# A change to a kernel

A Trainium2 kernel in raw Bass. Each change is traced through the code before it is run; then its result is given, and at the end why.

## The inputs

From the reference program:

~~~python
kernel_name = 'mk_seq_postln_d1_jaxref_r8_ddb7d6'
~~~

The reference program's inputs, by name, type and shape:

~~~text
L0_attn_x: float32 [2, 1024, 128]
L0_attn_norm_m_w: float32 [128]
L0_attn_in_proj_w: float32 [512, 128]
L0_attn_conv_w: float32 [256, 1, 4]
L0_attn_conv_b: float32 [256]
L0_attn_x_proj_w: float32 [33, 256]
L0_attn_dt_w: float32 [256, 1]
L0_attn_dt_b: float32 [256]
L0_attn_A_log: float32 [256, 16]
L0_attn_D_skip: float32 [256]
L0_attn_out_proj_w: float32 [128, 256]
L0_attn_norm_attn_w: float32 [128]
L0_attn_q_w: float32 [128, 128]
L0_attn_k_w: float32 [64, 128]
L0_attn_v_w: float32 [64, 128]
L0_attn_o_w: float32 [128, 128]
L0_attn_norm_ffn_w: float32 [128]
L0_attn_gate_w: float32 [341, 128]
L0_attn_up_w: float32 [341, 128]
L0_attn_down_w: float32 [128, 341]
L0_ffn_w1: float32 [128, 512]
L0_ffn_b1: float32 [512]
L0_ffn_w2: float32 [512, 128]
L0_ffn_b2: float32 [128]
~~~

## The kernel

This version passes the check below.

~~~python
import concourse.bass as bass
from concourse import mybir
from contextlib import ExitStack
BATCH, SEQ, D = 2, 1024, 128
DI, NSTATE, DCONV = 256, 16, 4
HEADS, KV, HD = 4, 2, 32
FFN, MLP = 341, 512
CT = 512
NC = SEQ // CT
NH = DI // 128
NS, DS = 4, 32
NG, DG = NSTATE // NS, DI // DS
QT = SEQ // 128
FM = [128, 128, FFN - 256]
MM = MLP // 128
EPS_RMS, EPS_LN = 1e-6, 1e-5
W_COLS = {"in": 512, "xp": 2 * 33, "out": 256, "q": 128, "k": 64, "v": 64, "o": 128, "gate": FFN,
          "up": FFN, "down": 384, "w1": 512, "w2": 512, "nm": 1, "na": 1, "nf": 1, "cb": 2, "dtw": 2,
          "dtb": 2, "dsk": 2, "b1": 4, "alog": 32}
C_COLS = {"ident": 128, "center": 128, "mean": 128, "selD": 128, "selB": 128, "selC": 128, "sum": 32,
          "mask": 128, "ones": 128}
def offsets(cols):
    at, out = 0, {}
    for name, n in cols.items():
        out[name] = (at, n)
        at += n
    return out, at
W_AT, W_ALL = offsets(W_COLS)
C_AT, C_ALL = offsets(C_COLS)
SIGNALS = {
    "square_ready": 8, "meansq_ready": 8, "log_ready": 8, "rstd_ready": 8, "xn_ready": 2,
    "inproj_ready": 8, "tanh_ready": 8, "gated_ready": 8,
    "xproj_ready": 2, "bc_ready": 2, "dtpre_ready": 4, "abs_ready": 2, "expabs_ready": 2, "log1p_ready": 2,
    "u_ready": 2, "resid_ready": 2, "relulog_ready": 2, "delta_ready": 2, "du_ready": 2,
    "rep_ready": 16, "b_stored": 8, "c_stored": 8,
    "drep_ready": 16, "durep_ready": 16, "decay_ready": 64, "drive_ready": 64, "state_ready": 64,
    "hc_ready": 64, "carry_ready": 32, "hc_summed": 64, "yskip_ready": 4, "y_ready": 4,
    "outproj_ready": 2, "h1_ready": 2, "xn2_ready": 2, "qk_ready": 2, "v_ready": 2, "qk_stored": 2, "v_stored": 2,
    "scores_ready": 32, "max_ready": 32, "probs_ready": 32, "rden_ready": 32, "probsn_ready": 32,
    "pt_ready": 36, "pt_even_stored": 18, "pt_odd_stored": 18, "pv_ready": 36, "attn_stored": 8,
    "oproj_ready": 2, "h2_ready": 2, "xn3_ready": 2,
    "gateup_ready": 6, "gtanh_ready": 6, "gsilu_ready": 6, "swiglu_ready": 6,
    "down_ready": 2, "h3_ready": 2, "sum_ready": 2, "centered_ready": 2, "ln1_ready": 2,
    "mlp_ready": 8, "gelu_ready": 8, "mlpout_ready": 2, "stats_ready": 8, "meanvar_ready": 8,
    "logvar_ready": 1, "rstd2_ready": 1, "out_ready": 1,
}
def build(nc, x, wts, cst, convw, b2, out):
    fp32, bf16 = mybir.dt.float32, mybir.dt.bfloat16
    ALU, ACT, AX = mybir.AluOpType, mybir.ActivationFunctionType, mybir.AxisListType
    LN_EXP = "natural_log_exp_and_others"
    ctx = ExitStack()
    with ctx:
        def sb(name, shape, dt=fp32):
            return ctx.enter_context(nc.sbuf_tensor(name, shape, dt))
        def sem(name):
            return ctx.enter_context(nc.semaphore(name))
        w_sb = sb("w_sb", [128, W_ALL])
        c_sb = sb("c_sb", [128, C_ALL])
        def W(name, a=0, b=None):
            at, n = W_AT[name]
            return w_sb[:, at + a:at + (n if b is None else b)]
        def C(name):
            at, n = C_AT[name]
            return c_sb[:, at:at + n]
        b2_sb = sb("b2_sb", [1, D])
        win_sb = sb("win_sb", [128, 2 * DI])
        wconv_sb = sb("wconv_sb", [128, DCONV, DI])
        wbc_sb = sb("wbc_sb", [128, NH, 4, 32])
        wdt_sb = sb("wdt_sb", [128, NH, 128])
        wout_sb = sb("wout_sb", [128, NH, D])
        wq_sb = sb("wq_sb", [128, D])
        wk_sb = sb("wk_sb", [128, HEADS, HD])
        wv_sb = sb("wv_sb", [128, KV * HD])
        wgate_sb = sb("wgate_sb", [128, FFN])
        wup_sb = sb("wup_sb", [128, FFN])
        wdown_sb = sb("wdown_sb", [128, 3, D])
        a_sb = sb("a_sb", [128, DG * NG])
        cbh_sb = sb("cbh_sb", [128, NH])
        dskh_sb = sb("dskh_sb", [128, NH])
        identb = sb("identb", [128, 128], bf16)
        maskb = sb("maskb", [128, 128], bf16)
        eps_sb = sb("eps_sb", [128, 2])
        x_sb = sb("x_sb", [128, SEQ])
        sq_sb = sb("sq_sb", [128, NC, CT])
        log_sb = sb("log_sb", [128, NC, CT])
        rstd_sb = sb("rstd_sb", [128, NC, CT])
        xn_sb = sb("xn_sb", [128, DCONV - 1 + SEQ])
        xs_sb = sb("xs_sb", [128, NC, NH, CT])
        zs_sb = sb("zs_sb", [128, NC, NH, CT])
        bc_sb = sb("bc_sb", [128, NC, CT])
        dt_sb = sb("dt_sb", [128, NC, NH, CT])
        e_sb = sb("e_sb", [128, NC, NH, CT])
        l_sb = sb("l_sb", [128, NC, NH, CT])
        delta_sb = sb("delta_sb", [128, NC, NH, CT])
        du_sb = sb("du_sb", [128, NC, NH, CT])
        brep_sb = sb("brep_sb", [128, NC, NG, CT])
        crep_sb = sb("crep_sb", [128, NC, NG, CT])
        NDEC, NDRV, NST, NHC = 6, 4, 4, 4
        decay_sb = sb("decay_sb", [128, NDEC, CT])
        drive_sb = sb("drive_sb", [128, NDRV, CT])
        state_sb = sb("state_sb", [128, NST, CT])
        hc_sb = sb("hc_sb", [128, NHC, CT])
        carry_sb = sb("carry_sb", [128, DG * NG])
        y_sb = dt_sb
        convw_sb = decay_sb[:, 0:2, :].rearrange("p a t -> p (a t)").rearrange("p (j d) -> p j d", j=DCONV)
        v_sb, th_sb = drive_sb, state_sb
        u_sb, r_sb = hc_sb[:, 0:2, :], hc_sb[:, 2:4, :]
        pt_sb = decay_sb[:, 0:2, :]
        out_sb = decay_sb[:, 2:4, :].rearrange("p a t -> p (a t)").rearrange("p (t d) -> p t d", t=QT)
        h1_sb = zs_sb[:, 0, :, :].rearrange("p a t -> p (a t)")
        xn2_sb = e_sb[:, 0, :, :].rearrange("p a t -> p (a t)")
        q_sb = e_sb[:, 1, :, :].rearrange("p a t -> p (a t)")
        k_sb = l_sb[:, 0, :, :].rearrange("p a t -> p (a t)")
        vt_sb = sb("vt_sb", [128, QT, KV * HD])
        probs_sb = [brep_sb[:, :, :, :].rearrange("p c g t -> p (c g t)"),
                    crep_sb[:, :, :, :].rearrange("p c g t -> p (c g t)")]
        negmax_sb = sb("negmax_sb", [128, QT * HEADS])
        den_sb = sb("den_sb", [128, QT * HEADS])
        rden_sb = sb("rden_sb", [128, QT * HEADS])
        attn_sb = l_sb[:, 1, :, :].rearrange("p a t -> p (a t)")
        h2_sb = du_sb[:, 0, :, :].rearrange("p a t -> p (a t)")
        swi_sb = brep_sb[:, :, 0:3, :]
        s_sb = delta_sb[:, 0, :, :]
        ln1_sb = delta_sb[:, 1, :, :]
        gelu_sb = crep_sb
        stats_sb = sb("stats_sb", [128, QT, 6])
        mv_sb = sb("mv_sb", [128, QT, 2])
        lv_sb = sb("lv_sb", [128, QT])
        spare_sb = sb("spare_sb", [128, 1])
        rs2_sb = sb("rs2_sb", [128, QT])
        ps = ctx.enter_context(nc.psum_tensor("ps", [128, 8 * CT], fp32))
        def bank(k, a=0, b=CT, rows=slice(0, 128)):
            return ps[rows, k * CT + a:k * CT + b]
        loaded = sem("loaded")
        x_loaded = sem("x_loaded")
        out_stored = sem("out_stored")
        setup_dve = sem("setup_dve")
        setup_act = sem("setup_act")
        setup_pool = sem("setup_pool")
        S = {name: sem(name) for name in SIGNALS}
        def turns(b):
            def wait(eng, name, k):
                eng.wait_ge(S[name], b * SIGNALS[name] + k)
            return wait
        block = ctx.enter_context(nc.Block())
        N_SETUP_DVE = 17
        @block.sync
        def _(sp):
            sp.dma_start(c_sb[:, :], cst).then_inc(loaded, 16)
            sp.dma_start(w_sb[:, :], wts).then_inc(loaded, 16)
            sp.dma_start(convw_sb[:, :, :].rearrange("p j d -> p (j d)"),
                         convw.to_broadcast([128, DCONV * DI])).then_inc(loaded, 16)
            sp.dma_start(b2_sb[:, :], b2).then_inc(loaded, 16)
            with sp.Fori(0, BATCH) as b:
                wait = turns(b)
                wait(sp, "sum_ready", 0)
                sp.dma_start(x_sb[:, :], x[:, bass.ds(b * SEQ, SEQ)]).then_inc(x_loaded, 16)
                wait(sp, "out_ready", 1)
                sp.dma_start(out[:, bass.ds(b * QT, QT), :], out_sb[:, :, :]).then_inc(out_stored, 16)
            sp.wait_ge(out_stored, 16 * BATCH)
        @block.gpsimd
        def _(pool):
            nc.gpsimd.memset(xn_sb[:, 0:DCONV - 1], 0.0)
            nc.gpsimd.memset(eps_sb[:, 0:1], EPS_RMS)
            nc.gpsimd.memset(eps_sb[:, 1:2], EPS_LN).then_inc(setup_pool, 1)
            with pool.Fori(0, BATCH) as b:
                wait = turns(b)
                for c in range(NC):
                    wait(pool, "delta_ready", c + 1)
                    nc.gpsimd.tensor_tensor(du_sb[:, c, :, :], delta_sb[:, c, :, :], xs_sb[:, c, :, :],
                                            ALU.mult).then_inc(S["du_ready"], 1)
                for i in range(64):
                    c, ng = i // 32, (i // 2) % 4
                    wait(pool, "state_ready", i + 1)
                    if ng == 0 and i % 32 == 0:
                        wait(pool, "c_stored", 4 * c + 4)
                    if i >= NHC:
                        wait(pool, "hc_summed", i - NHC + 1)
                    nc.gpsimd.tensor_tensor(hc_sb[:, i % NHC, :], state_sb[:, i % NST, :], crep_sb[:, c, ng, :],
                                            ALU.mult).then_inc(S["hc_ready"], 1)
        @block.scalar
        def _(act):
            act.wait_ge(loaded, 64)
            act.preload_act_table_set(LN_EXP)
            nc.scalar.activation(a_sb[:, :], W("alog"), ACT.Exp).then_inc(setup_act, 1)
            act.wait_ge(setup_pool, 1)
            def squares(src, k):
                nc.scalar.activation(sq_sb[:, k % 2, :], src, ACT.Square).then_inc(S["square_ready"], 1)
            def rstd(wait, k, eps):
                wait(act, "meansq_ready", k + 1)
                nc.scalar.activation(log_sb[:, k % 2, :], bank(6 + k % 2), ACT.Ln,
                                     bias=eps_sb[:, eps:eps + 1]).then_inc(S["log_ready"], 1)
                wait(act, "log_ready", k + 1)
                nc.scalar.activation(rstd_sb[:, k % 2, :], log_sb[:, k % 2, :], ACT.Exp,
                                     scale=-0.5).then_inc(S["rstd_ready"], 1)
            with act.Fori(0, BATCH) as b:
                wait = turns(b)
                act.preload_act_table_set(LN_EXP)
                act.wait_ge(x_loaded, 16 * b + 16)
                for c in range(NC):
                    squares(x_sb[:, c * CT:(c + 1) * CT], c)
                for c in range(NC):
                    rstd(wait, c, 0)
                act.preload_act_table_set("exp_and_others")
                act.wait_ge(setup_dve, N_SETUP_DVE)
                for u in range(8):
                    half = u % 2
                    wait(act, "inproj_ready", u + 1)
                    if u >= 4:
                        wait(act, "gated_ready", u - 3)
                    if u % 4 < 2:
                        nc.scalar.activation(v_sb[:, u % 4, :], bank(u % 4), ACT.Identity,
                                             bias=W("cb", half, half + 1))
                        nc.scalar.activation(th_sb[:, u % 4, :], bank(u % 4), ACT.Tanh, scale=0.5,
                                             bias=cbh_sb[:, half:half + 1]).then_inc(S["tanh_ready"], 1)
                    else:
                        nc.scalar.activation(th_sb[:, u % 4, :], bank(u % 4), ACT.Tanh,
                                             scale=0.5).then_inc(S["tanh_ready"], 1)
                act.preload_act_table_set(LN_EXP)
                for c in range(NC):
                    wait(act, "xproj_ready", c + 1)
                    nc.scalar.activation(bc_sb[:, c, :], bank(6), ACT.Copy).then_inc(S["bc_ready"], 1)
                    wait(act, "dtpre_ready", 2 * c + 2)
                    nc.scalar.activation(l_sb[:, c, :, :], dt_sb[:, c, :, :], ACT.Abs).then_inc(S["abs_ready"], 1)
                    for g in range(NG):
                        wait(act, "rep_ready", 8 * c + g + 1)
                        nc.scalar.activation(brep_sb[:, c, g, :], bank(g), ACT.Copy).then_inc(S["b_stored"], 1)
                    wait(act, "abs_ready", c + 1)
                    nc.scalar.activation(e_sb[:, c, :, :], l_sb[:, c, :, :], ACT.Exp,
                                         scale=-1.0).then_inc(S["expabs_ready"], 1)
                    wait(act, "expabs_ready", c + 1)
                    nc.scalar.activation(l_sb[:, c, :, :], e_sb[:, c, :, :], ACT.Ln,
                                         bias=C("ones")[:, 0:1]).then_inc(S["log1p_ready"], 1)
                for i in range(64):
                    s, pr = i % 2, (i // 8) % 4
                    ng = (i // 2) % 4
                    if ng == 0:
                        wait(act, "drep_ready", 2 * (i // 8) + s + 1)
                    if i >= NDEC:
                        wait(act, "state_ready", i - NDEC + 1)
                    col = (2 * pr + s) * NG + ng
                    nc.scalar.activation(decay_sb[:, i % NDEC, :], bank(s), ACT.Exp,
                                         scale=a_sb[:, col:col + 1]).then_inc(S["decay_ready"], 1)
                for c in range(NC):
                    wait(act, "h1_ready", c + 1)
                    squares(h1_sb[:, c * CT:(c + 1) * CT], 2 + c)
                    rstd(wait, 2 + c, 0)
                for c in range(NC):
                    wait(act, "qk_ready", c + 1)
                    nc.scalar.activation(q_sb[:, c * CT:(c + 1) * CT], bank(2 * c), ACT.Copy)
                    nc.scalar.activation(k_sb[:, c * CT:(c + 1) * CT], bank(2 * c + 1),
                                         ACT.Copy).then_inc(S["qk_stored"], 1)
                def transposed(t):
                    wait(act, "pt_ready", t + 1)
                    if t >= 2:
                        wait(act, "pv_ready", t - 1)
                    nc.scalar.activation(pt_sb[:, t % 2, :], bank(4 + t % 2),
                                         ACT.Copy).then_inc(S["pt_even_stored"], 1)
                for i in range(QT + 1):
                    for h in range(HEADS):
                        if i < QT:
                            n = i * HEADS + h
                            K = (i + 1) * 128
                            wait(act, "max_ready", n + 1)
                            nc.scalar.activation(probs_sb[i % 2][:, h * SEQ:h * SEQ + K],
                                                 ps[:, (h % 2) * 2 * CT:(h % 2) * 2 * CT + K], ACT.Exp,
                                                 bias=negmax_sb[:, n:n + 1],
                                                 accum_out=den_sb[:, n:n + 1]).then_inc(S["probs_ready"], 1)
                        for t in tiles_of(i - 1, h):
                            if t % 2 == 0:
                                transposed(t)
                    if i >= 1:
                        wait(act, "pv_ready", first_tile(i))
                        nc.scalar.activation(attn_sb[:, (i - 1) * 128:i * 128],
                                             bank(6 + (i - 1) % 2, 0, 128),
                                             ACT.Copy).then_inc(S["attn_stored"], 1)
                for c in range(NC):
                    wait(act, "h2_ready", c + 1)
                    squares(h2_sb[:, c * CT:(c + 1) * CT], 4 + c)
                    rstd(wait, 4 + c, 0)
                act.preload_act_table_set("exp_and_others")
                for u in range(6):
                    rows = slice(0, FM[u % 3])
                    wait(act, "gateup_ready", u + 1)
                    if u >= 4:
                        wait(act, "gsilu_ready", u - 3)
                    nc.scalar.activation(th_sb[rows, u % 4, :], bank(2 * (u % 2), rows=rows), ACT.Tanh,
                                         scale=0.5).then_inc(S["gtanh_ready"], 1)
                act.preload_act_table_set(LN_EXP)
                for c in range(NC):
                    wait(act, "centered_ready", c + 1)
                    squares(bank(4 + c), 6 + c)
                for c in range(NC):
                    rstd(wait, 6 + c, 1)
                for u in range(8):
                    m = u % MM
                    wait(act, "mlp_ready", u + 1)
                    nc.scalar.activation(gelu_sb[:, u // MM, m, :], bank(u % 4), ACT.Gelu,
                                         bias=W("b1", m, m + 1)).then_inc(S["gelu_ready"], 1)
                act.preload_act_table_set(LN_EXP)
                wait(act, "meanvar_ready", 8)
                nc.scalar.activation(lv_sb[:, :], mv_sb[:, :, 1], ACT.Ln,
                                     bias=eps_sb[:, 1:2]).then_inc(S["logvar_ready"], 1)
                wait(act, "logvar_ready", 1)
                nc.scalar.activation(rs2_sb[:, :], lv_sb[:, :], ACT.Exp,
                                     scale=-0.5).then_inc(S["rstd2_ready"], 1)
        @block.vector
        def _(dve):
            dve.wait_ge(loaded, 64)
            n_setup = [0]
            def done(ins):
                n_setup[0] += 1
                ins.then_inc(setup_dve, 1)
            done(nc.vector.tensor_scalar(win_sb[:, :], W("in"), W("nm"), None, ALU.mult))
            done(nc.vector.tensor_scalar(wbc_sb[:, :, :, :],
                                         W("xp").rearrange("p (h n) -> p h n", h=NH)[:, :, 0:32]
                                         .rearrange("p h (a n) -> p h a n", a=1).to_broadcast([128, NH, 4, 32]),
                                         0.5, None, ALU.mult))
            for h in range(NH):
                done(nc.vector.tensor_scalar(wdt_sb[:, h, :], W("xp", 33 * h + 32, 33 * h + 33)
                                             .to_broadcast([128, 128]), 0.5, None, ALU.mult))
            done(nc.vector.tensor_scalar(wout_sb[:, :, :].rearrange("p h n -> p (h n)"), W("out"), 0.5, None,
                                         ALU.mult))
            done(nc.vector.tensor_scalar(wq_sb[:, :], W("q"), W("na"), float(HD) ** -0.5, ALU.mult, ALU.mult))
            done(nc.vector.tensor_scalar(wk_sb[:, :, :].rearrange("p (k r) d -> p k r d", k=KV),
                                         W("k").rearrange("p (k a d) -> p k a d", k=KV, a=1)
                                         .to_broadcast([128, KV, HEADS // KV, HD]),
                                         W("na"), None, ALU.mult))
            done(nc.vector.tensor_scalar(wv_sb[:, :], W("v"), W("na"), None, ALU.mult))
            done(nc.vector.tensor_scalar(wgate_sb[:, :], W("gate"), W("nf"), None, ALU.mult))
            done(nc.vector.tensor_scalar(wup_sb[:, :], W("up"), W("nf"), None, ALU.mult))
            done(nc.vector.tensor_scalar(wdown_sb[:, :, :].rearrange("p h n -> p (h n)"), W("down"), 0.5, None,
                                         ALU.mult))
            done(nc.vector.tensor_scalar(cbh_sb[:, :], W("cb"), 0.5, None, ALU.mult))
            done(nc.vector.tensor_scalar(dskh_sb[:, :], W("dsk"), 0.5, None, ALU.mult))
            done(nc.vector.tensor_copy(identb[:, :], C("ident")))
            done(nc.vector.tensor_copy(maskb[:, :], C("mask")))
            dve.wait_ge(setup_act, 1)
            done(nc.vector.tensor_scalar(a_sb[:, :], a_sb[:, :], -1.0, None, ALU.mult))
            dve.wait_ge(setup_dve, n_setup[0])
            for j in range(DCONV):
                last = nc.vector.tensor_tensor(wconv_sb[:, j, :], win_sb[:, 0:DI], convw_sb[:, j, :], ALU.mult)
            done(last)
            assert n_setup[0] == N_SETUP_DVE
            dve.wait_ge(setup_pool, 1)
            with dve.Fori(0, BATCH) as b:
                wait = turns(b)
                dve.wait_ge(x_loaded, 16 * b + 16)
                for c in range(NC):
                    wait(dve, "rstd_ready", c + 1)
                    nc.vector.tensor_tensor(xn_sb[:, DCONV - 1 + c * CT:DCONV - 1 + (c + 1) * CT],
                                            x_sb[:, c * CT:(c + 1) * CT], rstd_sb[:, c, :],
                                            ALU.mult).then_inc(S["xn_ready"], 1)
                for u in range(8):
                    c, half = u // 4, u % 2
                    wait(dve, "tanh_ready", u + 1)
                    src = v_sb[:, u % 4, :] if u % 4 < 2 else bank(u % 4)
                    dst = xs_sb if u % 4 < 2 else zs_sb
                    nc.vector.scalar_tensor_tensor(out=dst[:, c, half, :], in0=th_sb[:, u % 4, :], scalar=1.0, in1=src,
                                                   op0=ALU.add, op1=ALU.mult).then_inc(S["gated_ready"], 1)
                for c in range(NC):
                    wait(dve, "xproj_ready", c + 1)
                    for h in range(NH):
                        nc.vector.tensor_scalar(dt_sb[:, c, h, :], bank(7), W("dtw", h, h + 1), W("dtb", h, h + 1),
                                                ALU.mult, ALU.add).then_inc(S["dtpre_ready"], 1)
                    for g in range(NG):
                        wait(dve, "rep_ready", 8 * c + 4 + g + 1)
                        nc.vector.tensor_copy(crep_sb[:, c, g, :], bank(g)).then_inc(S["c_stored"], 1)
                    wait(dve, "expabs_ready", c + 1)
                    nc.vector.tensor_scalar(u_sb[:, :, :], e_sb[:, c, :, :], 1.0, None,
                                            ALU.add).then_inc(S["u_ready"], 1)
                    wait(dve, "u_ready", c + 1)
                    nc.vector.scalar_tensor_tensor(out=r_sb[:, :, :], in0=u_sb[:, :, :], scalar=-1.0,
                                                   in1=e_sb[:, c, :, :], op0=ALU.add,
                                                   op1=ALU.subtract).then_inc(S["resid_ready"], 1)
                    wait(dve, "log1p_ready", c + 1)
                    nc.vector.scalar_tensor_tensor(out=delta_sb[:, c, :, :], in0=dt_sb[:, c, :, :], scalar=0.0,
                                                   in1=l_sb[:, c, :, :], op0=ALU.max,
                                                   op1=ALU.add).then_inc(S["relulog_ready"], 1)
                    wait(dve, "relulog_ready", c + 1)
                    nc.vector.tensor_tensor(delta_sb[:, c, :, :], delta_sb[:, c, :, :], r_sb[:, :, :],
                                            ALU.subtract).then_inc(S["delta_ready"], 1)
                def drive(i):
                    c, s, ng = i // 32, i % 2, (i // 2) % 4
                    if ng == 0:
                        wait(dve, "durep_ready", 2 * (i // 8) + s + 1)
                    if i % 32 == 0:
                        wait(dve, "b_stored", 4 * c + 4)
                    if i >= NDRV:
                        wait(dve, "state_ready", i - NDRV + 1)
                    nc.vector.tensor_tensor(drive_sb[:, i % NDRV, :], bank(2 + s), brep_sb[:, c, ng, :],
                                            ALU.mult).then_inc(S["drive_ready"], 1)
                def finish_y(k):
                    c, h = k // NH, k % NH
                    wait(dve, "hc_summed", 16 * (k + 1))
                    nc.vector.scalar_tensor_tensor(out=y_sb[:, c, h, :], in0=xs_sb[:, c, h, :],
                                                   scalar=dskh_sb[:, h:h + 1], in1=bank(4 + h), op0=ALU.mult,
                                                   op1=ALU.add).then_inc(S["yskip_ready"], 1)
                    wait(dve, "yskip_ready", k + 1)
                    nc.vector.tensor_tensor(y_sb[:, c, h, :], y_sb[:, c, h, :], zs_sb[:, c, h, :],
                                            ALU.mult).then_inc(S["y_ready"], 1)
                drive(0)
                drive(1)
                for i in range(64):
                    c, tile = i // 32, i % 32
                    if i + 2 < 64:
                        drive(i + 2)
                    wait(dve, "decay_ready", i + 1)
                    wait(dve, "drive_ready", i + 1)
                    if i >= NST:
                        wait(dve, "hc_ready", i - NST + 1)
                    if c:
                        wait(dve, "carry_ready", tile + 1)
                    nc.vector.tensor_tensor_scan(state_sb[:, i % NST, :], decay_sb[:, i % NDEC, :],
                                                 drive_sb[:, i % NDRV, :], carry_sb[:, tile:tile + 1] if c else 0.0,
                                                 ALU.mult, ALU.add).then_inc(S["state_ready"], 1)
                    if c == 0:
                        wait(dve, "state_ready", i + 1)
                        nc.vector.tensor_copy(carry_sb[:, tile:tile + 1],
                                              state_sb[:, i % NST, CT - 1:CT]).then_inc(S["carry_ready"], 1)
                    if i % 16 == 5 and i > 16:
                        finish_y(i // 16 - 1)
                finish_y(3)
                for c in range(NC):
                    wait(dve, "outproj_ready", c + 1)
                    nc.vector.tensor_tensor(h1_sb[:, c * CT:(c + 1) * CT], x_sb[:, c * CT:(c + 1) * CT], bank(c),
                                            ALU.add).then_inc(S["h1_ready"], 1)
                for c in range(NC):
                    wait(dve, "rstd_ready", 2 + c + 1)
                    nc.vector.tensor_tensor(xn2_sb[:, c * CT:(c + 1) * CT], h1_sb[:, c * CT:(c + 1) * CT],
                                            rstd_sb[:, c, :], ALU.mult).then_inc(S["xn2_ready"], 1)
                for c in range(NC):
                    wait(dve, "v_ready", c + 1)
                    nc.vector.tensor_copy(vt_sb[:, 4 * c:4 * c + 4, :].rearrange("p a n -> p (a n)"),
                                          bank(4 + c, 0, 256)).then_inc(S["v_stored"], 1)
                def transposed(t):
                    wait(dve, "pt_ready", t + 1)
                    if t >= 2:
                        wait(dve, "pv_ready", t - 1)
                    nc.vector.tensor_copy(pt_sb[:, t % 2, :], bank(4 + t % 2)).then_inc(S["pt_odd_stored"], 1)
                for i in range(QT + 1):
                    for h in range(HEADS + 1):
                        if i < QT and h < HEADS:
                            n = i * HEADS + h
                            K = (i + 1) * 128
                            wait(dve, "scores_ready", n + 1)
                            nc.vector.tensor_reduce(negmax_sb[:, n:n + 1],
                                                    ps[:, (h % 2) * 2 * CT:(h % 2) * 2 * CT + K], AX.X, ALU.max,
                                                    negate=True).then_inc(S["max_ready"], 1)
                        if h < HEADS:
                            for t in tiles_of(i - 1, h):
                                if t % 2:
                                    transposed(t)
                        if i < QT and h >= 1:
                            n = i * HEADS + h - 1
                            K = (i + 1) * 128
                            wait(dve, "probs_ready", n + 1)
                            nc.vector.reciprocal(rden_sb[:, n:n + 1], den_sb[:, n:n + 1]).then_inc(S["rden_ready"], 1)
                            wait(dve, "rden_ready", n + 1)
                            p = probs_sb[i % 2][:, (h - 1) * SEQ:(h - 1) * SEQ + K]
                            nc.vector.tensor_scalar(p, p, rden_sb[:, n:n + 1], None,
                                                    ALU.mult).then_inc(S["probsn_ready"], 1)
                for c in range(NC):
                    wait(dve, "oproj_ready", c + 1)
                    nc.vector.tensor_tensor(h2_sb[:, c * CT:(c + 1) * CT], h1_sb[:, c * CT:(c + 1) * CT], bank(c),
                                            ALU.add).then_inc(S["h2_ready"], 1)
                for c in range(NC):
                    wait(dve, "rstd_ready", 4 + c + 1)
                    nc.vector.tensor_tensor(xn2_sb[:, c * CT:(c + 1) * CT], h2_sb[:, c * CT:(c + 1) * CT],
                                            rstd_sb[:, c, :], ALU.mult).then_inc(S["xn3_ready"], 1)
                for u in range(6):
                    c, m = u // 3, u % 3
                    rows = slice(0, FM[m])
                    wait(dve, "gtanh_ready", u + 1)
                    nc.vector.scalar_tensor_tensor(out=v_sb[rows, u % 4, :], in0=th_sb[rows, u % 4, :], scalar=1.0,
                                                   in1=bank(2 * (u % 2), rows=rows), op0=ALU.add,
                                                   op1=ALU.mult).then_inc(S["gsilu_ready"], 1)
                    wait(dve, "gsilu_ready", u + 1)
                    nc.vector.tensor_tensor(swi_sb[rows, c, m, :], v_sb[rows, u % 4, :],
                                            bank(2 * (u % 2) + 1, rows=rows), ALU.mult).then_inc(S["swiglu_ready"], 1)
                for c in range(NC):
                    wait(dve, "down_ready", c + 1)
                    nc.vector.tensor_tensor(s_sb[:, c, :], h2_sb[:, c * CT:(c + 1) * CT], bank(6 + c),
                                            ALU.add).then_inc(S["h3_ready"], 1)
                    wait(dve, "h3_ready", c + 1)
                    nc.vector.tensor_tensor(s_sb[:, c, :], s_sb[:, c, :], x_sb[:, c * CT:(c + 1) * CT],
                                            ALU.add).then_inc(S["sum_ready"], 1)
                for c in range(NC):
                    wait(dve, "rstd_ready", 6 + c + 1)
                    nc.vector.tensor_tensor(ln1_sb[:, c, :], rstd_sb[:, c, :], bank(4 + c),
                                            ALU.mult).then_inc(S["ln1_ready"], 1)
                for t in range(QT):
                    wait(dve, "mlpout_ready", t // 4 + 1)
                    nc.vector.bn_stats(stats_sb[:, t, :], bank(6 + t // 4, (t % 4) * 128, (t % 4) * 128 + 128)
                                       ).then_inc(S["stats_ready"], 1)
                wait(dve, "stats_ready", QT)
                nc.vector.memset(spare_sb[:, :], 0.0)
                for t in range(QT):
                    nc.vector.bn_aggr(mv_sb[:, t, :], stats_sb[:, t, :]).then_inc(S["meanvar_ready"], 1)
                wait(dve, "rstd2_ready", 1)
                wait(dve, "meanvar_ready", 8)
                dve.wait_ge(out_stored, 16 * b)
                for t in range(QT):
                    last = nc.vector.tensor_scalar(out_sb[:, t, :],
                                                   bank(6 + t // 4, (t % 4) * 128, (t % 4) * 128 + 128),
                                                   mv_sb[:, t, 0:1], rs2_sb[:, t:t + 1], ALU.subtract, ALU.mult)
                last.then_inc(S["out_ready"], 1)
        @block.tensor
        def _(pe):
            mm = nc.tensor.matmul
            def meansq(wait, k):
                wait(pe, "square_ready", k + 1)
                mm(bank(6 + k % 2), C("mean"), sq_sb[:, k % 2, :], start=True,
                   stop=True).then_inc(S["meansq_ready"], 1)
            pe.wait_ge(loaded, 64)
            pe.wait_ge(setup_dve, N_SETUP_DVE)
            with pe.Fori(0, BATCH) as b:
                wait = turns(b)
                for c in range(NC):
                    meansq(wait, c)
                for u in range(8):
                    c, half = u // 4, u % 2
                    wait(pe, "xn_ready", c + 1)
                    if u >= 4:
                        wait(pe, "gated_ready", u - 3)
                    if u % 4 < 2:
                        for j in range(DCONV):
                            last = mm(bank(u % 4), wconv_sb[:, j, half * 128:(half + 1) * 128],
                                      xn_sb[:, c * CT + j:c * CT + j + CT], start=(j == 0), stop=(j == DCONV - 1))
                    else:
                        last = mm(bank(u % 4), win_sb[:, DI + half * 128:DI + (half + 1) * 128],
                                  xn_sb[:, DCONV - 1 + c * CT:DCONV - 1 + (c + 1) * CT], start=True, stop=True)
                    last.then_inc(S["inproj_ready"], 1)
                for c in range(NC):
                    wait(pe, "gated_ready", 4 * c + 2)
                    if c:
                        wait(pe, "bc_ready", c)
                        wait(pe, "dtpre_ready", 2 * c)
                    for h in range(NH):
                        mm(bank(6), wbc_sb[:, h, :, :].rearrange("p a n -> p (a n)"), xs_sb[:, c, h, :],
                           start=(h == 0), stop=(h == NH - 1))
                    for h in range(NH):
                        last = mm(bank(7), wdt_sb[:, h, :], xs_sb[:, c, h, :], start=(h == 0), stop=(h == NH - 1))
                    last.then_inc(S["xproj_ready"], 1)
                    wait(pe, "bc_ready", c + 1)
                    for g in range(NG):
                        if c:
                            wait(pe, "c_stored", 4 * (c - 1) + g + 1)
                        else:
                            wait(pe, "gated_ready", 5 + g)
                        mm(bank(g), C("selB")[32 * g:32 * g + 32, :], bc_sb[32 * g:32 * g + 32, c, :], start=True,
                           stop=True).then_inc(S["rep_ready"], 1)
                    for g in range(NG):
                        wait(pe, "b_stored", 4 * c + g + 1)
                        mm(bank(g), C("selC")[32 * g:32 * g + 32, :], bc_sb[32 * g:32 * g + 32, c, :], start=True,
                           stop=True).then_inc(S["rep_ready"], 1)
                def spread(p):
                    c = p // 4
                    for s in range(2):
                        dg = 2 * (p % 4) + s
                        h, j = dg // 4, dg % 4
                        rows = slice(32 * j, 32 * j + 32)
                        if p == 0:
                            wait(pe, "c_stored", 8)
                            wait(pe, "du_ready", 1)
                        else:
                            wait(pe, "drive_ready", 8 * p - 1 + s)
                        if p == 4 and s == 0:
                            wait(pe, "du_ready", 2)
                        mm(bank(2 + s), C("selD")[rows, :], du_sb[rows, c, h, :], start=True,
                           stop=True).then_inc(S["durep_ready"], 1)
                        if p:
                            wait(pe, "decay_ready", 8 * p - 1 + s)
                        mm(bank(s), C("selD")[rows, :], delta_sb[rows, c, h, :], start=True,
                           stop=True).then_inc(S["drep_ready"], 1)
                spread(0)
                for i in range(64):
                    c, pr, ng, s = i // 32, (i // 8) % 4, (i // 2) % 4, i % 2
                    dg = 2 * pr + s
                    h, j = dg // 4, dg % 4
                    if i % 8 == 4 and i + 8 < 64 + 4:
                        spread(i // 8 + 1)
                    if c and pr % 2 == 0 and ng == 0:
                        wait(pe, "yskip_ready", NH * (c - 1) + h + 1)
                    wait(pe, "hc_ready", i + 1)
                    mm(bank(4 + h, rows=slice(32 * j, 32 * j + 32)), C("sum"), hc_sb[:, i % NHC, :],
                       start=(ng == 0), stop=(ng == NG - 1)).then_inc(S["hc_summed"], 1)
                for c in range(NC):
                    for h in range(NH):
                        wait(pe, "y_ready", NH * c + h + 1)
                        last = mm(bank(c), wout_sb[:, h, :], y_sb[:, c, h, :], start=(h == 0), stop=(h == NH - 1))
                    last.then_inc(S["outproj_ready"], 1)
                for c in range(NC):
                    meansq(wait, 2 + c)
                for c in range(NC):
                    wait(pe, "xn2_ready", c + 1)
                    xn2 = xn2_sb[:, c * CT:(c + 1) * CT]
                    wait(pe, "h1_ready", 2)
                    mm(bank(2 * c), wq_sb[:, :], xn2, start=True, stop=True)
                    mm(bank(2 * c + 1), wk_sb[:, :, :].rearrange("p a n -> p (a n)"), xn2, start=True,
                       stop=True).then_inc(S["qk_ready"], 1)
                    for t in range(4):
                        last = mm(bank(4 + c, 64 * t, 64 * t + 64), xn2[:, t * 128:(t + 1) * 128], wv_sb[:, :],
                                  start=True, stop=True)
                    last.then_inc(S["v_ready"], 1)
                def scores(i, h):
                    n = i * HEADS + h
                    rows = slice(32 * h, 32 * h + 32)
                    wait(pe, "qk_stored", NC)
                    if n >= 2:
                        wait(pe, "probs_ready", n - 1)
                    for k0 in range(0, (i + 1) * 128, CT):
                        k1 = min(k0 + CT, (i + 1) * 128)
                        diag = k1 == (i + 1) * 128
                        last = mm(bank(2 * (h % 2) + k0 // CT, 0, k1 - k0), q_sb[rows, i * 128:(i + 1) * 128],
                                  k_sb[rows, k0:k1], start=True, stop=not diag)
                    last = mm(bank(2 * (h % 2) + k0 // CT, k1 - k0 - 128, k1 - k0), identb[:, :], maskb[:, :],
                              start=False, stop=True)
                    last.then_inc(S["scores_ready"], 1)
                STORED = ("pt_even_stored", "pt_odd_stored")
                def transpose(t):
                    i, j = tile_at(t)
                    wait(pe, "probsn_ready", (i + 1) * HEADS)
                    if t >= 2:
                        wait(pe, STORED[t % 2], t // 2)
                    elif t == 0:
                        wait(pe, "v_stored", 1)
                    else:
                        wait(pe, "v_stored", 2)
                    for h in range(HEADS):
                        last = nc.tensor.transpose(bank(4 + t % 2, h * 128, (h + 1) * 128),
                                                   probs_sb[i % 2][:, h * SEQ + j * 128:h * SEQ + (j + 1) * 128],
                                                   C("ident"))
                    last.then_inc(S["pt_ready"], 1)
                def weighted(t):
                    i, j = tile_at(t)
                    wait(pe, STORED[t % 2], t // 2 + 1)
                    if j == 0 and i >= 2:
                        wait(pe, "attn_stored", i - 1)
                    for h in range(HEADS):
                        kv = h // (HEADS // KV)
                        last = mm(bank(6 + i % 2, 0, 128, rows=slice(32 * h, 32 * h + 32)),
                                  vt_sb[:, j, kv * HD:(kv + 1) * HD], pt_sb[:, t % 2, h * 128:(h + 1) * 128],
                                  start=(j == 0), stop=(j == i))
                    last.then_inc(S["pv_ready"], 1)
                for i in range(QT + 1):
                    for h in range(HEADS):
                        if i < QT:
                            scores(i, h)
                        for t in tiles_of(i - 1, h):
                            transpose(t)
                            if t > first_tile(i - 1):
                                weighted(t - 1)
                    if i >= 1:
                        weighted(first_tile(i) - 1)
                for c in range(NC):
                    wait(pe, "attn_stored", 4 * c + 4)
                    wait(pe, "probs_ready", 32)
                    mm(bank(c), W("o"), attn_sb[:, c * CT:(c + 1) * CT], start=True,
                       stop=True).then_inc(S["oproj_ready"], 1)
                for c in range(NC):
                    meansq(wait, 4 + c)
                for u in range(6):
                    c, m = u // 3, u % 3
                    rows = slice(0, FM[m])
                    wait(pe, "xn3_ready", c + 1)
                    wait(pe, "h2_ready", 2)
                    if u >= 2:
                        wait(pe, "swiglu_ready", u - 1)
                    xn3 = xn2_sb[:, c * CT:(c + 1) * CT]
                    mm(bank(2 * (u % 2), rows=rows), wgate_sb[:, m * 128:m * 128 + FM[m]], xn3, start=True, stop=True)
                    mm(bank(2 * (u % 2) + 1, rows=rows), wup_sb[:, m * 128:m * 128 + FM[m]], xn3, start=True,
                       stop=True).then_inc(S["gateup_ready"], 1)
                for c in range(NC):
                    for m in range(3):
                        wait(pe, "swiglu_ready", 3 * c + m + 1)
                        last = mm(bank(6 + c), wdown_sb[0:FM[m], m, :], swi_sb[0:FM[m], c, m, :], start=(m == 0),
                                  stop=(m == 2))
                    last.then_inc(S["down_ready"], 1)
                for c in range(NC):
                    wait(pe, "sum_ready", c + 1)
                    mm(bank(4 + c), C("center"), s_sb[:, c, :], start=True,
                       stop=True).then_inc(S["centered_ready"], 1)
                for c in range(NC):
                    meansq(wait, 6 + c)
                for u in range(8):
                    c, m = u // MM, u % MM
                    wait(pe, "ln1_ready", c + 1)
                    if u >= 4:
                        wait(pe, "gelu_ready", u - 3)
                    mm(bank(u % 4), W("w1", m * 128, (m + 1) * 128), ln1_sb[:, c, :], start=True,
                       stop=True).then_inc(S["mlp_ready"], 1)
                for c in range(NC):
                    wait(pe, "gelu_ready", MM * (c + 1))
                    for t in range(4):
                        o = bank(6 + c, t * 128, (t + 1) * 128)
                        mm(o, ln1_sb[:, c, t * 128:(t + 1) * 128], C("ident"), start=True, stop=False)
                        mm(o, C("ones")[0:1, :], b2_sb[:, :], start=False, stop=False)
                        for m in range(MM):
                            last = mm(o, gelu_sb[:, c, m, t * 128:(t + 1) * 128], W("w2", m * 128, (m + 1) * 128),
                                      start=False, stop=(m == MM - 1))
                    last.then_inc(S["mlpout_ready"], 1)
def first_tile(i):
    return i * (i + 1) // 2
def tile_at(t):
    i = 0
    while first_tile(i + 1) <= t:
        i += 1
    return i, t - first_tile(i)
def tiles_of(i, quarter):
    if i < 0:
        return range(0)
    n = i + 1
    a, b = n * quarter // 4, n * (quarter + 1) // 4
    return range(first_tile(i) + a, first_tile(i) + b)
def kernel(**inputs):
    import numpy as np
    import concourse.bacc as bacc
    from concourse.bass_utils import run_bass_kernel_spmd
    f = {k.replace("L0_", ""): np.asarray(v) for k, v in inputs.items()}
    def halves(a, n):
        return a.reshape(n, 128, -1).transpose(1, 0, 2).reshape(128, -1)
    down = np.zeros((384, D), np.float32)
    down[:FFN] = f["attn_down_w"].T
    alog = f["attn_A_log"].reshape(DG, DS, NG, NS).transpose(3, 1, 0, 2).reshape(128, DG * NG)
    parts = {
        "in": f["attn_in_proj_w"].T, "xp": halves(f["attn_x_proj_w"].T, 2), "out": halves(f["attn_out_proj_w"].T, 2),
        "q": f["attn_q_w"].T, "k": f["attn_k_w"].T, "v": f["attn_v_w"].T, "o": f["attn_o_w"].T,
        "gate": f["attn_gate_w"].T, "up": f["attn_up_w"].T, "down": halves(down, 3),
        "w1": f["ffn_w1"], "w2": halves(f["ffn_w2"], 4),
        "nm": f["attn_norm_m_w"][:, None], "na": f["attn_norm_attn_w"][:, None], "nf": f["attn_norm_ffn_w"][:, None],
        "cb": f["attn_conv_b"].reshape(2, 128).T, "dtw": f["attn_dt_w"].reshape(2, 128).T,
        "dtb": f["attn_dt_b"].reshape(2, 128).T, "dsk": f["attn_D_skip"].reshape(2, 128).T,
        "b1": f["ffn_b1"].reshape(4, 128).T, "alog": alog,
    }
    wts = np.ascontiguousarray(np.concatenate([parts[k] for k in W_COLS], axis=1))
    p, q = np.arange(128)[:, None], np.arange(128)[None, :]
    eye = (p == q).astype(np.float32)
    consts = {
        "ident": eye, "center": eye - np.float32(1 / 128), "mean": np.full((128, 128), 1 / 128, np.float32),
        "selD": (p % 32 == q % 32).astype(np.float32),
        "selB": (p % 32 == 4 * (p // 32) + q // 32) * np.float32(0.5),
        "selC": (p % 32 == 16 + 4 * (p // 32) + q // 32).astype(np.float32),
        "sum": (p % 32 == np.arange(32)[None, :]).astype(np.float32),
        "mask": np.where(q > p, np.float32(-1e30), np.float32(0)),
        "ones": np.ones((128, 128), np.float32),
    }
    cst = np.ascontiguousarray(np.concatenate([consts[k] for k in C_COLS], axis=1).astype(np.float32))
    arrays = {
        "x": np.ascontiguousarray(f["attn_x"].reshape(BATCH * SEQ, D).T), "wts": wts, "cst": cst,
        "convw": np.ascontiguousarray(f["attn_conv_w"][:, 0, :].T.reshape(1, -1)), "b2": f["ffn_b2"].reshape(1, D),
    }
    nc = bacc.Bacc("TRN2", target_bir_lowering=False, num_devices=1)
    args = [nc.dram_tensor(n, a.shape, mybir.dt.float32, kind="ExternalInput").ap() for n, a in arrays.items()]
    out = nc.dram_tensor("out", (128, BATCH * QT, D), mybir.dt.float32, kind="ExternalOutput").ap()
    build(nc, *args, out)
    r = run_bass_kernel_spmd(nc, [arrays], core_ids=[0])
    return np.ascontiguousarray(r.results[0]["out"].transpose(1, 0, 2)).reshape(BATCH, SEQ, D)
~~~

## The check

Each version is built for the chip and then run in the instruction-level simulator with its race detector on. The run must end, and the outputs must be finite and agree with the reference within bounds. A version can fail by a data race, a semaphore race, a deadlock, NaN or inf, wrong values, a read of memory that it has not written, or a refusal by the build. The simulator fills memory that was never written with NaN and refuses most reads of bytes that still belong to an earlier tile.

## Change 1, to the kernel above

~~~diff
--- before.py
+++ after.py
@@ -133,7 +133,7 @@
             return ps[rows, k * CT + a:k * CT + b]
         loaded = sem("loaded")
         x_loaded = sem("x_loaded")
-        out_stored = sem("out_stored")
+        out_free = sem("out_free")
         setup_dve = sem("setup_dve")
         setup_act = sem("setup_act")
         setup_pool = sem("setup_pool")
@@ -150,14 +150,15 @@
             sp.dma_start(w_sb[:, :], wts).then_inc(loaded, 16)
             sp.dma_start(convw_sb[:, :, :].rearrange("p j d -> p (j d)"),
                          convw.to_broadcast([128, DCONV * DI])).then_inc(loaded, 16)
-            sp.dma_start(b2_sb[:, :], b2).then_inc(loaded, 16)
-            with sp.Fori(0, BATCH) as b:
-                wait = turns(b)
-                wait(sp, "sum_ready", 0)
-                sp.dma_start(x_sb[:, :], x[:, bass.ds(b * SEQ, SEQ)]).then_inc(x_loaded, 16)
-                wait(sp, "out_ready", 1)
-                sp.dma_start(out[:, bass.ds(b * QT, QT), :], out_sb[:, :, :]).then_inc(out_stored, 16)
-            sp.wait_ge(out_stored, 16 * BATCH)
+            sp.dma_start(b2_sb[:, :], b2).then_inc(out_free, 16)
+            sp.dma_start(x_sb[:, :], x[:, 0:SEQ]).then_inc(x_loaded, 16)
+            for b in range(BATCH):
+                if b + 1 < BATCH:
+                    sp.wait_ge(S["sum_ready"], NC * (b + 1))
+                    sp.dma_start(x_sb[:, :], x[:, (b + 1) * SEQ:(b + 2) * SEQ]).then_inc(x_loaded, 16)
+                sp.wait_ge(S["out_ready"], b + 1)
+                sp.dma_start(out[:, b * QT:(b + 1) * QT, :], out_sb[:, :, :]).then_inc(out_free, 16)
+            sp.wait_ge(out_free, 16 + 16 * BATCH)
         @block.gpsimd
         def _(pool):
             nc.gpsimd.memset(xn_sb[:, 0:DCONV - 1], 0.0)
@@ -180,7 +181,7 @@
                                             ALU.mult).then_inc(S["hc_ready"], 1)
         @block.scalar
         def _(act):
-            act.wait_ge(loaded, 64)
+            act.wait_ge(loaded, 48)
             act.preload_act_table_set(LN_EXP)
             nc.scalar.activation(a_sb[:, :], W("alog"), ACT.Exp).then_inc(setup_act, 1)
             act.wait_ge(setup_pool, 1)
@@ -231,6 +232,7 @@
                     wait(act, "expabs_ready", c + 1)
                     nc.scalar.activation(l_sb[:, c, :, :], e_sb[:, c, :, :], ACT.Ln,
                                          bias=C("ones")[:, 0:1]).then_inc(S["log1p_ready"], 1)
+                act.wait_ge(out_free, 16 * b + 16)
                 for i in range(64):
                     s, pr = i % 2, (i // 8) % 4
                     ng = (i // 2) % 4
@@ -306,7 +308,7 @@
                                      scale=-0.5).then_inc(S["rstd2_ready"], 1)
         @block.vector
         def _(dve):
-            dve.wait_ge(loaded, 64)
+            dve.wait_ge(loaded, 48)
             n_setup = [0]
             def done(ins):
                 n_setup[0] += 1
@@ -499,7 +501,7 @@
                     nc.vector.bn_aggr(mv_sb[:, t, :], stats_sb[:, t, :]).then_inc(S["meanvar_ready"], 1)
                 wait(dve, "rstd2_ready", 1)
                 wait(dve, "meanvar_ready", 8)
-                dve.wait_ge(out_stored, 16 * b)
+                dve.wait_ge(out_free, 16 * b + 16)
                 for t in range(QT):
                     last = nc.vector.tensor_scalar(out_sb[:, t, :],
                                                    bank(6 + t // 4, (t % 4) * 128, (t % 4) * 128 + 128),
@@ -512,7 +514,8 @@
                 wait(pe, "square_ready", k + 1)
                 mm(bank(6 + k % 2), C("mean"), sq_sb[:, k % 2, :], start=True,
                    stop=True).then_inc(S["meansq_ready"], 1)
-            pe.wait_ge(loaded, 64)
+            pe.wait_ge(loaded, 48)
+            pe.wait_ge(out_free, 16)
             pe.wait_ge(setup_dve, N_SETUP_DVE)
             with pe.Fori(0, BATCH) as b:
                 wait = turns(b)
~~~

### Trace

1. The diff, hunk by hunk.
 - `out_stored` becomes `out_free`.
 - SP: the `b2` load now increments `out_free` instead of `loaded`. The `Fori` becomes a Python loop. `x[:, 0:SEQ]` is loaded at once, and the load of batch b+1 is issued after `sum_ready >= NC*(b+1)`, ahead of the wait on `out_ready`. The store increments `out_free`, and the last wait is 16+32=48.
 - ACT: `loaded` 64 becomes 48. A new `act.wait_ge(out_free, 16 * b + 16)` stands before the decay loop.
 - DVE: `loaded` becomes 48, and the wait before writing `out_sb` is `out_free >= 16*b+16`.
 - PE: `loaded` becomes 48, plus `out_free >= 16`.

2. `loaded`. The DMAs left on it are `c_sb`, `w_sb` and `convw_sb`: 3*16=48. The Trainium skill, on DMA, says only the full count shows that data has landed, and that two DMAs sharing a semaphore make partial counts meaningless. Here 48 is the sum of all of them, so no partial count can meet it. `convw_sb`, `W(...)` and `C(...)` are safe on all three engines.

3. `b2_sb`. It is read only by PE in `mm(o, C("ones")[0:1, :], b2_sb[:, :], ...)`. Can PE read it early? `pe.wait_ge(out_free, 16)` stands before the loop, and the only `out_free` increment possible then is that of `b2`, because store 0 needs `out_ready` 1, which needs PE's own work. Closed by that line.

4. `out_free` as a mixed counter. Values: `b2` gives 16, store 0 gives 32, store 1 gives 48. Batch 0: ACT and DVE wait for 16. Store 0 is issued after `out_ready` 1, which follows DVE's wait and, through `rstd2_ready`, ACT's wait. Batch 1: both wait for 32. Store 1 follows `out_ready` 2, which again follows both. No wait can be met by a different increment. The last SP wait of 48 is reached. No fault.

5. `out_sb` against the decay slots. `out_sb = decay_sb[:, 2:4, :]`, and batch 1's ACT writes slot 2 at i=2 and slot 3 at i=3. Can store 0 still be reading? The new ACT wait in batch 1 is 32, which includes store 0's full completion, and it precedes i=0. Closed. Slots 0 and 1 held `convw_sb`, which DVE consumed before `setup_dve` reached 17, a value ACT waits for.

6. `x_sb` overwritten by the early load. For b=0 SP waits for `sum_ready >= 2`. Readers in batch 0: ACT's `squares(x_sb...)`, DVE's `xn`, `h1_sb`, and the sum `s_sb + x_sb`. The last increments `sum_ready` to 2 on c=1. ACT's squares finished before `meansq` and so long before. DVE is strict FIFO, and c=0's sum has incremented too. No later line of batch 0 reads `x_sb`: `ln1_sb` comes from `rstd_sb` and bank 4+c. Safe.

7. Deadlock. SP order: x0, wait sum 2, x1, wait out 1, store 0, wait out 2, store 1. Sum 2 precedes out 1 on DVE in batch 0, and ACT's batch-1 wait for 32 needs store 0, which needs only batch-0 work. No cycle.

8. What the old order also provided. In the passing code the SP loop ran `wait(sp, "out_ready", 1)` of batch 0 before the load of x for batch 1, so `x_loaded` 32 implied that DVE had finished batch 0 entirely. Now `x_loaded` 32 implies only `sum_ready` 2. Question: what do batch 1's first instructions touch while batch 0's tail runs?

9. Batch 0's tail. PE ends with `o = bank(6 + c, t * 128, (t + 1) * 128)`, filling banks 6 and 7, `mlpout_ready` 2. DVE does `bn_stats` on banks 6 and 7, `bn_aggr`, then ACT does `lv_sb` and `rs2_sb`, `rstd2_ready` 1. Only then DVE runs eight `tensor_scalar(out_sb[:, t, :], bank(6 + t // 4, ...), ...)`: t=0..3 read bank 6, t=4..7 read bank 7, and the last increments `out_ready`.

10. Batch 1's head. After the `rs2_sb` instruction ACT passes to b=1: `preload_act_table_set(LN_EXP)`, `act.wait_ge(x_loaded, 32)`, then `squares(x_sb[:, 0:CT], 0)` with `square_ready` 9. `x_loaded` 32 may have been met long before, since the load was issued before the centering, the MLP and the statistics. PE, idle after `mlpout_ready` 2, waits in `meansq` for `square_ready >= 8 + 1` and writes `bank(6 + k % 2)`: k=0 bank 6, k=1 bank 7, 512 columns each, `start=True`.

11. Does anything order PE's bank 6 write after DVE's output reads? PE's chain is `square_ready` 9, from ACT, after `rs2_sb` and `x_loaded` 32. DVE's reads begin after `rstd2_ready` 1, also after `rs2_sb`, and end with `out_ready` 1, which only SP waits for. SP's use of it now gates store 0 alone. `out_free` 32, which would carry it, is waited for by ACT only before the decay loop, and by PE never beyond 16. So both sides branch from the same ACT instruction with no edge between them: PE's write of banks 6 and 7 is unordered with DVE's reads.

12. Could another wait on the path cover it? `meansq` has one wait, and squares write `sq_sb`, whose last readers were batch 0's matmuls. No wait in the head names `out_ready`, `stats_ready` or `meanvar_ready`. The Trainium skill's PSUM page states that a TensorE write and a VectorE read in one bank and quadrant at once raise a collision and that the hardware does not arbitrate. All 128 partitions are used by both, so the quadrants coincide.

13. Weighing. The counters, `b2_sb`, `x_sb` and `out_sb` all hold. The missing edge is present in every build, and wherever timing happens to fall, the accesses to bank 6 and 7 have no order between them. Wrong output rows could follow from it, but the race is met first. The forecast is a data race on PSUM banks 6 and 7 between batch 1's mean-square matmul and batch 0's final normalization.

Verdict before the run: it fails with a data race (chance of passing: 4 in 100).

### Result

The version failed with a data race.

~~~text
PsumBankConflict: PSUM bank conflict (core 0): PE WRITE(ps) and the earlier DVE READ(ps) both use PSUM bank 6, partitions 0-31, and nothing orders them: the earlier instruction is DVE instruction #381 and engine PE is only synchronized with DVE instructions through #377.
Prior Instruction I-2404 : DVE TensorScalarPtr out=[dt.float32@decay_sb_set+1408:[[3072, 128], [1, 128]]] in=[dt.float32@ps_set+3456:[[4096, 128], [1, 128]], dt.float32@mv_sb_set+6:[[16, 128], [1, 1]], dt.float32@rs2_sb_set+3:[[8, 128], [1, 1]]] op0=AluOpType.subtract reverse0=False op1=AluOpType.mult reverse1=False apply_transpose=False is_tensor_scalar_addr=False is_scalar_tensor_tensor=False is_tensor_tensor_scan=False negate_second_output=False 
Current Instruction I-2426 :  PE Matmult wait:S[square_ready]>=R[PE_tmp_2423] out=[dt.float32@ps_set+3072:[[4096, 128], [1, 512]]] in=[dt.float32@sq_sb_set:[[1024, 128], [1, 512]], dt.float32@c_sb_set+256:[[1056, 128], [1, 128]]] start_tensor_calc=True stop_tensor_calc=True tile_size=(128, 128) tile_position=(0, 0)  update:S[meansq_ready]++1
~~~

## Trying a fix

Step 11 found it. The message's DVE #381 is the t=3 `tensor_scalar` on bank 6 (`ps` 3456, `rs2_sb` 3). PE knows DVE only through #377, the last `bn_aggr`. PE must wait for batch 0's `out_ready` before its first `meansq`, which keeps the early x load.

~~~diff
--- before.py
+++ after.py
@@ -520,4 +520,5 @@
             with pe.Fori(0, BATCH) as b:
                 wait = turns(b)
+                wait(pe, "out_ready", 0)
                 for c in range(NC):
                     meansq(wait, c)
~~~

The new wait asks for 0 in batch 0 and 1 in batch 1, so both banks are free before `meansq` writes them. It adds no cycle, because `out_ready` 1 needs only batch 0 work, and no later increment can be mistaken for it. Before that point ACT's batch 1 squares touch only `x_sb` and `sq_sb`, whose old uses are ordered. A hidden fault elsewhere in the overlap is the remaining risk, and it looks small. Chance of passing: 93 in 100.

The patched version passed the check.

The run confirms that PE's wait on `out_ready` closes the race; it was not run on a chip. The patch cures it and keeps the early `x` load, but since `out_ready` rises only after the last output read, it also holds the bank 6 matmul behind the bank 7 reads, with which it has no conflict. "PE must wait" is too strong: ACT could wait for `out_ready` before its first `squares`, which would hold those back too.

## Why change 1 failed

Before the change `x_loaded` 32 carried the order: SP ran `wait(sp, "out_ready", 1)` before the next `Fori` turn loaded `x`, so DVE's output reads were done. The deciding rule, that an unordered PE write and DVE read in one bank and quadrant conflict, is in the message and the Trainium skill's PSUM page. On a chip an overlap would raise an error and could give the read wrong data (not run).

The trace in hindsight. The forecast was right. Step 11 decided it, step 8 found the lost order in SP's loop, and steps 9 and 10 gave the two accesses to bank 6. The result shows the bank 6 pair; the bank 7 pair in step 13 follows from the same lines, but the message does not show it. The counts in steps 2, 4 and 7 hold on the printed lines, and the patched version keeps them unchanged. Step 10 is too strong where it puts the load before the centering: SP waits for `sum_ready` 2, but PE's first centering matmul needs only `sum_ready` 1 and may run before the load. The finding does not rest on that clause.

To carry over. When a load is issued earlier in a loop, list what its old wait also ordered: here the wait that delayed the load was the only thing keeping the next turn's first PSUM write behind the last turn's final reads.
